# A change to a kernel

A Trainium2 kernel in raw Bass. Each change is traced through the code before it is run; then its result is given, and at the end why.

## The inputs

From the reference program:

~~~python
kernel_name = 'mk_cond_resid_d4_seqx_r2_4bebe5'
~~~

The reference program's inputs, by name, type and shape:

~~~text
x: float32 [32, 128, 2048]
cond_128: float32 [32, 128]
fside_S_0: float32 [128]
L0_cond_W0: float32 [128, 128]
L0_cond_b0: float32 [128]
L0_cond_W1: float32 [128, 128]
L0_cond_b1: float32 [128]
L0_cond_W2: float32 [128, 8]
L0_cond_b2: float32 [8]
L0_cond_weight: float32 [8, 128, 128, 1]
L0_cond_bias_k: float32 [8, 128]
L1_cond_weight: float32 [128, 32, 9]
L1_cond_c_weight: float32 [128, 128]
L2_cond_W0: float32 [128, 128]
L2_cond_b0: float32 [128]
L2_cond_W1: float32 [128, 128]
L2_cond_b1: float32 [128]
L2_cond_W2: float32 [128, 8]
L2_cond_b2: float32 [8]
L2_cond_weight: float32 [8, 128, 128, 1]
L2_cond_bias_k: float32 [8, 128]
L3_cond_W0: float32 [128, 128]
L3_cond_b0: float32 [128]
L3_cond_W1: float32 [128, 128]
L3_cond_b1: float32 [128]
L3_cond_W2: float32 [128, 8]
L3_cond_b2: float32 [8]
L3_cond_weight: float32 [8, 128, 128, 1]
L3_cond_bias_k: float32 [8, 128]
~~~

## The kernel

This version passes the check below. Parts that the changes do not touch are left out, as marked.

~~~python
import itertools
from contextlib import ExitStack
import concourse.bass as bass
from concourse import mybir
F32 = mybir.dt.float32
F32R = mybir.dt.float32r
ALU = mybir.AluOpType
ACT = mybir.ActivationFunctionType
AX_X = mybir.AxisListType.X
P = 128
B = 32
L = 2048
K = 8
PH = 4
G = 4
CG = P // G
T = L // PH
TAPS = 9
SHIFTS = 3
TAPMATS = SHIFTS * PH
# ... lines 21 to 31 stand in the diff
HALVES = 2
PER = PH // HALVES
YBUFS = 4
CONV_A = 18
LAG = 2
LAST_WAIT = 5
N_COND, N_B0, N_B1, N_W0 = 0, B, B + NL, B + 2 * NL
N_W1 = N_W0 + NL * P
N_W2 = N_W1 + NL * P
N_B2 = N_W2 + NL * K
# ... lines 42 to 49 stand in the diff
    if value > 0:
        eng.wait_ge(semaphore, value)
def cond_resid_kernel(nc, x, net, consts, mix, bias, conv, c_weight, w3, out):
    with ExitStack() as ctx:
        def sb(name, shape, dt=F32):
            return ctx.enter_context(nc.sbuf_tensor(name, shape, dt))
        def sem(name):
            return ctx.enter_context(nc.semaphore(name))
        def two(name, shape, dt=F32):
            return [sb(f"{name}{j}", shape, dt) for j in range(2)]
        x_sb = two("x_sb", [P, G, T])
        x_hi = two("x_hi", [P, PER, T], F32R)
        x_lo = two("x_lo", [P, PER, T], F32R)
        x1_hi = two("x1_hi", [P, PH, T + 2], F32R)
        x1_lo = two("x1_lo", [P, PH, T + 2], F32R)
        x2_hi = two("x2_hi", [P, G, T], F32R)
        x2_lo = two("x2_lo", [P, G, T], F32R)
        y_all = sb("y_all", [P, YBUFS, PER, T])
        a0_hi = two("a0_hi", [P, G, P], F32R)
        a0_lo = two("a0_lo", [P, G, P], F32R)
        m_hi = two("m_hi", [P, G, P], F32R)
        m_lo = two("m_lo", [P, G, P], F32R)
        a0_rep = sb("a0_rep", [P, 2, G, PAIR, P])
        m_rep = sb("m_rep", [P, 2, G, PAIR, P])
        a0_all = sb("a0_all", [P, B, P])
        m_all = sb("m_all", [P, B, P])
        conv_hi = sb("conv_hi", [P, TAPMATS, P], F32R)
        conv_lo = sb("conv_lo", [P, TAPMATS, P], F32R)
# ... lines 78 to 87 stand in the diff
        conv_f = sb("conv_f", [P, TAPMATS, P])
        cw_sb = sb("cw_sb", [P, P])
        d_sb = sb("d_sb", [P, B])
        bias_sb = sb("bias_sb", [K, NL, P])
        att3_diag = sb("att3_diag", [K, K, B])
        ones_k = sb("ones_k", [K, P])
        idle_sb = sb("idle_sb", [P, 2 * P], F32R)
        hid0 = sb("hid0", [P, NL, B])
        hid1 = sb("hid1", [P, NL, B])
        lmax = sb("lmax", [NB, 1])
        lsub = sb("lsub", [NB, K])
# ... lines 99 to 124 stand in the diff
        w1_sb = net_sb[:, N_W1:N_W1 + NL * P].rearrange("p (n m) -> p n m", n=NL)
        w2_sb = net_sb[:, N_W2:N_W2 + NL * K].rearrange("p (n k) -> p n k", n=NL)
        b2_sb, ones_sb = net_sb[0:NL, N_B2:N_B2 + K], net_sb[0:NL, N_ONES:N_ONES + NB]
        b0_sb, b1_sb = net_sb[:, N_B0:N_B0 + NL], net_sb[:, N_B1:N_B1 + NL]
        def banks(name, n):
            return ctx.enter_context(nc.psum_tensor(name, [P, n, T], F32))
# ... lines 131 to 137 stand in the diff
        bias_loaded = sem("bias_loaded")
        c_weight_loaded = sem("c_weight_loaded")
        d_ready = sem("d_ready")
        d_saved = sem("d_saved")
        d_loaded = sem("d_loaded")
        conv_loaded = sem("conv_loaded")
        e_loaded = sem("e_loaded")
        x_loaded = [sem(f"x_loaded{j}") for j in range(2)]
        x_first = [sem(f"x_first{j}") for j in range(2)]
# ... lines 147 to 151 left out
        chain = sem("chain")
        pool_chain = sem("pool_chain")
        h_made = [sem(f"h{n}_made") for n in range(2)]
        gelus = [sem(f"gelus{n}") for n in range(2)]
        logits_made = sem("logits_made")
        logits_less_max = sem("logits_less_max")
# ... lines 158 to 172 stand in the diff
        mix_out_a = sem("mix_out_a")
        c_made = sem("c_made")
        bias_out = sem("bias_out")
        c2_att_ready = sem("c2_att_ready")
        e_made = sem("e_made")
        e_out = sem("e_out")
        m_made = sem("m_made")
        m_out = sem("m_out")
# ... lines 181 to 184 left out
        x_hi_done = sem("x_hi_done")
        x_lo_done = sem("x_lo_done")
        l0_done = sem("l0_done")
        x1_hi_done = sem("x1_hi_done")
        x1_lo_done = sem("x1_lo_done")
        conv_done = sem("conv_done")
        x2_hi_done = sem("x2_hi_done")
        x2_lo_done = sem("x2_lo_done")
        y_done = sem("y_done")
        y_out = sem("y_out")
# ... lines 195 to 218 stand in the diff
            def load_half(n, h):
                sp.dma_start(x_sb[n % 2][:, PER * h:PER * (h + 1)],
                             x[n, :, PER * h:PER * (h + 1), :]).then_inc(x_first[h], DMA)
            def load(n):
                wait(sp, x_lo_done, HALVES * (n - 1))
                sp.dma_start(x_sb[n % 2][:], x[n]).then_inc(x_loaded[n % 2], DMA)
            def save(src, scratch, first, last, saved):
                sp.dma_start(scratch[first:last].rearrange("q p x -> p q x"),
                             src[:, PAIR * first:PAIR * last, :].rearrange("p (q n) m -> p q (n m)",
                                                                           n=PAIR)).then_inc(saved, DMA)
            def replicate(scratch, dst, loaded, pair, phases):
                for p in phases:
                    sp.dma_start(dst[rows(p), pair % 2].rearrange("c g n m -> c g (n m)"),
                                 scratch[pair].rearrange("(g c) x -> c g x", g=G)).then_inc(loaded[pair % 2], DMA)
            def replicate_a0(pair, phases):
                if pair < B // PAIR:
                    sp.wait_ge(a0_saved[min(pair, 1)], DMA)
                    wait(sp, a0_split, 2 * PAIR * (pair - 1))
                    replicate(a0_dram, a0_rep, a0_rep_loaded, pair, phases)
            def replicate_m(pair, phases):
                if pair < B // PAIR:
                    sp.wait_ge(m_saved[min(PAIR * pair // QUAD, 1)], DMA)
                    wait(sp, m_split, 2 * PAIR * (pair - 1))
                    replicate(m_dram, m_rep, m_rep_loaded, pair, phases)
            def store_last(p):
                k = HALVES * (B - 1) + p // PER
                if p % 2 == 0:
                    sp.wait_ge(y_out, PH * (B - 1) + p // 2 + 1)
                else:
                    sp.wait_ge(last_out, p // 2 + 1)
                sp.dma_start(out[B - 1, :, p, :], y_all[:, k % YBUFS, p % PER]).then_inc(stored[k % YBUFS], DMA)
            def store(n, h):
# ... lines 251 to 258 stand in the diff
            sp.dma_start(cw_sb[:], c_weight).then_inc(c_weight_loaded, DMA)
            for n in range(1, NL):
                sp.dma_start(mix_f[n], mix[:, n]).then_inc(mix_loaded[n], DMA)
# ... lines 262 to 281 stand in the diff
            sp.wait_ge(e_made, 1)
            sp.wait_ge(bias_out, 1)
            replicate_m(0, range(PH))
            load(3)
            sp.wait_ge(m_out, B // QUAD)
            save(m_all, m_dram, QUAD // PAIR, B // PAIR, m_saved[1])
            for n in range(B):
                part = range(PER * (n % 2), PER * (n % 2 + 1))
# ... lines 290 to 295 left out
                    store(n - 1, 1)
            for p in range(PH):
                store_last(p)
            for j in range(YBUFS):
                parts = HALVES * B // YBUFS + (j in [(HALVES * (B - 1) + h) % YBUFS for h in range(HALVES)])
                sp.wait_ge(stored[j], DMA * parts)
# ... lines 302 to 308 stand in the diff
                pe.matmul(h_ps[layer][n], w, a, start=True, stop=True).then_inc(h_made[layer], 1)
            def logits():
                pe.matmul(logits_ps[0:NB], ones_sb, b2_sb, start=True, stop=False, skip_group_check=True)
                for n in range(NL):
                    pe.wait_ge(gelus[1], n + 1)
                    mm = pe.matmul(logits_ps[rows(n)], hid1[:, n, :], w2_sb[:, n, :], start=False, stop=True,
                                   skip_group_check=True)
                mm.then_inc(logits_made, 1)
# ... lines 317 to 323 stand in the diff
                          stop=True).then_inc(att_t_made, 1)
            def fill(n):
                for _ in range(n):
                    pe.matmul(prep_ps[1][:, 0:2 * P], idle_sb[:, 0:P], idle_sb[:], start=True, stop=True)
# ... lines 328 to 357 stand in the diff
                pe.wait_ge(bias_loaded, DMA)
                pe.wait_ge(ones_set, 1)
                pe.wait_ge(att3_diag_ready, 1)
                pe.wait_ge(d_ready, 1)
                pe.matmul(c0_ps, bias_sb[:, 0, :], att_t[:, 0, :], start=True, stop=True)
                pe.matmul(att3_ps.rearrange("p k n -> p (k n)"), ones_k[:], att3_diag[:].rearrange("j k n -> j (k n)"),
                          start=True, stop=True)
                pe.matmul(c2_ps, bias_sb[:, 1, :], att_t[:, 1, :], start=True, stop=True).then_inc(c_made, 1)
            def bias_e(options):
                if 0 in options:
                    pe.wait_ge(e_loaded, DMA)
                    pe.wait_ge(c2_att_ready, 1)
                    for n in range(1, NL):
                        pe.matmul(e_ps, bias_sb[:, n, :], att_t[:, n, :], start=(n == 1), stop=False)
                for k in options:
                    mm = pe.matmul(e_ps, w3_sb[:, k, :], c2_att[:, k, :], start=False, stop=(k == K - 1))
# ... lines 374 to 392 stand in the diff
                            mm.then_inc(l0_done, 1)
                        yield
            def conv_steps(n, g):
                if n == 0 and g == 0:
# ... lines 397 to 403 stand in the diff
                for j in range(TAPMATS):
                    s, q = j // PH, j % PH
                    for w, a in ((conv_hi, x1_hi), (conv_lo, x1_hi), (conv_hi, x1_lo)):
                        mm = pe.matmul(cv_ps[:, g, :], w[rows(g), j, :], a[n % 2][rows(g), q, s:s + T],
                                       start=(i == 0), stop=(i == steps - 1))
                        i += 1
                        if i == steps:
                            mm.then_inc(conv_done, 1)
                        yield
            def out_bank(n, p):
                return (cv_ps if n == B - 1 else aux_ps)[:, p, :]
            def out_steps(n, p):
                pe.wait_ge(m_split, 2 * (n + 1))
                pe.wait_ge(x2_lo_done, PH * (n + 1))
                if n + 2 < B:
                    pe.wait_ge(x1_lo_done, PH * (n + 2) + p + 1)
                elif n + 2 == B:
                    pe.wait_ge(y_out, PH * (n - 1) + p + 1)
                i, steps = 0, 3 * G
                for g in range(G):
                    for w, a in ((m_hi, x2_hi), (m_lo, x2_hi), (m_hi, x2_lo)):
                        mm = pe.matmul(out_bank(n, p), w[n % 2][rows(p), g, :], a[n % 2][rows(p), g, :],
                                       start=(i == 0), stop=(i == steps - 1))
                        i += 1
                        if i == steps:
                            mm.then_inc(y_done, 1)
# ... lines 430 to 441 left out
                yield from conv_steps(B - 1, g)
                yield from out_steps(B - 2, g)
                for _ in range(LAST_WAIT - LAG * g):
                    yield
                yield from out_steps(B - 1, g)
            def in_turn(quads):
# ... lines 448 to 473 stand in the diff
            def gelu(layer, n):
# ... lines 475 to 498 stand in the diff
                    nc.scalar.activation(x1_hi[n % 2][:, p, 1:T + 1], aux_ps[:, p, :], ACT.Identity,
                                         bias=c0_all[:, n:n + 1]).then_inc(x1_hi_done, 1)
            def x2_out(n):
                if n == 0:
                    act.wait_ge(d_loaded, PH * DMA)
                for g in range(G):
                    act.wait_ge(conv_done, PH * n + g + 1)
                    nc.scalar.activation(x2_hi[n % 2][:, g, :], cv_ps[:, g, :], ACT.Identity,
                                         bias=d_all[:, g, n:n + 1]).then_inc(x2_hi_done, 1)
            def evacuate_y(n, phases=range(PH)):
                for p in phases:
                    k = HALVES * n + p // PER
                    if p % PER == 0:
                        wait(act, stored[k % YBUFS], DMA * (k // YBUFS))
                    act.wait_ge(y_done, PH * n + p + 1)
                    bank = cv_ps if n == B - 1 else aux_ps
                    nc.scalar.activation(y_all[:, k % YBUFS, p % PER, :], bank[:, p, :], ACT.Identity,
                                         bias=e_all[:, n:n + 1]).then_inc(y_out, 1)
# ... lines 517 to 538 stand in the diff
                    x2_out(n - 1)
                if n + 1 < B:
                    x1_out(n + 1)
                if n == 1:
                    act.wait_ge(e_out, 1)
                if 0 < n < B - 2:
# ... lines 545 to 548 left out
            evacuate_y(B - 1, range(0, PH, 2))
        @block.gpsimd
        def _(pool):
            nc.gpsimd.memset(ones_k[:], 1.0).then_inc(ones_set, 1)
            for j in range(2):
                for buf in (x1_hi[j], x1_lo[j]):
# ... lines 555 to 568 stand in the diff
                pool.wait_ge(a0_rep_loaded[pair % 2], DMA * PH * (pair // 2 + 1))
                wait(pool, l0_done, PH * (n - 1))
                nc.gpsimd.tensor_copy(a0_hi[n % 2][:], src).then_inc(a0_split, 1)
                pool.wait_ge(a0_split, 2 * n + 1)
                nc.gpsimd.tensor_tensor(a0_lo[n % 2][:], src, a0_hi[n % 2][:].bitcast(F32),
                                        ALU.subtract).then_inc(a0_split, 1)
            def split_m(n):
                pair = n // PAIR
                src = m_rep[:, pair % 2, :, n % PAIR, :]
                pool.wait_ge(m_rep_loaded[pair % 2], DMA * PH * (pair // 2 + 1))
                wait(pool, y_done, PH * (n - 1))
                nc.gpsimd.tensor_copy(m_hi[n % 2][:], src).then_inc(m_split, 1)
                pool.wait_ge(m_split, 2 * n + 1)
# ... lines 582 to 604 stand in the diff
                split_m(n)
        @block.vector
        def _(dve):
            steps = [0]
            def after(ins):
# ... lines 610 to 627 stand in the diff
                split_x_lo(n, h)
            def x1_out(n):
                for p in range(PH):
                    dve.wait_ge(x1_hi_done, PH * n + p + 1)
                    nc.vector.scalar_tensor_tensor(x1_lo[n % 2][:, p, 1:T + 1], aux_ps[:, p, :], c0_all[:, n:n + 1],
                                                   x1_hi[n % 2][:, p, 1:T + 1].bitcast(F32), ALU.add,
                                                   ALU.subtract).then_inc(x1_lo_done, 1)
            def x2_out(n):
                if n == 0:
                    dve.wait_ge(d_loaded, PH * DMA)
                for g in range(G):
                    dve.wait_ge(x2_hi_done, PH * n + g + 1)
# ... lines 640 to 703 stand in the diff
                k = HALVES * (B - 1) + p // PER
                dve.wait_ge(stored[k % YBUFS], DMA * (k // YBUFS))
                dve.wait_ge(y_done, PH * (B - 1) + p + 1)
                nc.vector.tensor_scalar(y_all[:, k % YBUFS, p % PER, :], cv_ps[:, p, :], e_all[:, B - 1:B], None,
                                        ALU.add).then_inc(last_out, 1)
_INS = ["x", "net", "consts", "mix", "bias", "conv", "c_weight", "w3"]
def kernel(**inputs):
    import numpy as np
    import concourse.bacc as bacc
    from concourse.bass_utils import run_bass_kernel_spmd
    a = {n: np.asarray(v) for n, v in inputs.items()}
    layers = ("L0", "L2", "L3")
    def stack(name, axis):
        return np.stack([a[f"{n}_cond_{name}"] for n in layers], axis=axis)
    taps = a["L1_cond_weight"].reshape(G, CG, CG, TAPS)
    conv = np.zeros((G, CG, SHIFTS, PH, PH, CG), np.float32)
    for s in range(SHIFTS):
        for q in range(PH):
            for p in range(PH):
                k = PH * (s - 1) + q - p + TAPS // 2
# ... lines 724 to 730 stand in the diff
        "net": np.concatenate([a["cond_128"].T, stack("b0", 1), stack("b1", 1), stack("W0", 1).reshape(P, NL * P),
                               stack("W1", 1).reshape(P, NL * P), stack("W2", 1).reshape(P, NL * K),
# ... lines 733 to 740 stand in the diff
        "bias": stack("bias_k", 1).reshape(K, NL * P),
        "w3": w[2].transpose(2, 0, 1).reshape(P, K * P),
        "conv": conv.reshape(P, TAPMATS, P),
        "c_weight": a["L1_cond_c_weight"].T,
    }
    nc = bacc.Bacc("TRN2", target_bir_lowering=False, num_devices=1)
    arrays, args = {}, []
    for name in _INS:
        v = np.ascontiguousarray(laid[name])
        arrays[f"in_{name}_dram"] = v
        args.append(nc.dram_tensor(f"in_{name}_dram", v.shape, mybir.dt.from_np(v.dtype), kind="ExternalInput").ap())
    args.append(nc.dram_tensor("out_dram", (B, P, PH, T), F32, kind="ExternalOutput").ap())
    cond_resid_kernel(nc, *args)
    got = run_bass_kernel_spmd(nc, [arrays], core_ids=[0]).results[0]["out_dram"]
    return np.ascontiguousarray(got.transpose(0, 1, 3, 2)).reshape(B, P, L)
~~~

## The check

Each version is built for the chip and then run in the instruction-level simulator with its race detector on. The run must end, and the outputs must be finite and agree with the reference within bounds. A version can fail by a data race, a semaphore race, a deadlock, NaN or inf, wrong values, a read of memory that it has not written, or a refusal by the build. The simulator fills memory that was never written with NaN and refuses most reads of bytes that still belong to an earlier tile. The race detector takes semaphore waits and drains, with what follows from them, as order. Queue order serves between TensorE's matmuls and transposes, except in the row-tile case below; on another engine it does not order a compute instruction's write after an earlier compute instruction's read, whatever the distance. It also counts as data races, when nothing orders them, two engines on one PSUM bank and 32-partition quadrant, reads included; two matmuls from different row tiles of one tiling mode into one bank and quadrant; and two Pool instructions in which different Q7 cores both read or both write the same 16 partitions, the cores being counted from each operand's start partition. A wait on an engine's compute instruction covers its earlier compute instructions. Most reads of SBUF or PSUM bytes last written under another tensor's name are refused, padding included.

## Change 1, to the kernel above

~~~diff
--- before.py
+++ after.py
@@ -21,11 +21,11 @@
 NL = 3
 OG = 16
 NOG = P // OG
-HO = OG // 2
-HALF_ROWS = P // 2
-ROUND = 2
-ROUNDS = NOG // ROUND
-MIXES = NL * ROUNDS
+HO = OG // G
+LANES = 4
+MIXES = NL * NOG
+BY_SCALAR = [t % 2 == 0 or t == 9 for t in range(MIXES)]
+DIAGONAL = OG * (LANES - 1) + HO
 DMA = 16
 PAIR = 2
 QUAD = 4
@@ -42,8 +42,6 @@
 N_ONES = N_B2 + K
 NB = NL * B
 NET_COLS = N_ONES + NB
-def half_rows(h):
-    return slice(HALF_ROWS * h, HALF_ROWS * (h + 1))
 def rows(g):
     return slice(CG * g, CG * (g + 1))
 def wait(eng, semaphore, value):
@@ -78,10 +76,11 @@
         c0_all = sb("c0_all", [P, B])
         d_all = sb("d_all", [P, G, B])
         e_all = sb("e_all", [P, B])
-        consts_sb = sb("consts_sb", [P, P + OG + HO + 1 + CG])
-        eye_sb, diagonal_sb = consts_sb[:, 0:P], consts_sb[:, P:P + OG]
-        mask_sb = consts_sb[:, P + OG:P + OG + HO]
-        fside_sb, eye32_sb = consts_sb[:, P + OG + HO:P + OG + HO + 1], consts_sb[:, P + OG + HO + 1:]
+        consts_sb = sb("consts_sb", [P, P + DIAGONAL + HO + 1 + CG])
+        eye_sb, diagonal_sb = consts_sb[:, 0:P], consts_sb[:, P:P + DIAGONAL]
+        mask_sb = consts_sb[:, P + DIAGONAL:P + DIAGONAL + HO]
+        fside_sb = consts_sb[:, P + DIAGONAL + HO:P + DIAGONAL + HO + 1]
+        eye32_sb = consts_sb[:, P + DIAGONAL + HO + 1:]
         a0_dram = nc.dram_tensor("a0_pairs", [B // PAIR, P, PAIR * P], F32).ap()
         d_dram = nc.dram_tensor("d_rows", [P, B], F32).ap()
         m_dram = nc.dram_tensor("m_pairs", [B // PAIR, P, PAIR * P], F32).ap()
@@ -99,26 +98,26 @@
         lexp = sb("lexp", [NB, K])
         lsum = sb("lsum", [NB, 1])
         linv = sb("linv", [NB, 1])
-        shares = sb("shares", [NB, 2, K, HO])
-        att_hi = sb("att_hi", [P, NL, B], F32R)
+        shares = sb("shares", [NB, LANES, K, HO])
+        spread = sb("spread", [P, NL, B, HO])
         att_t = sb("att_t", [K, NL, B])
         c2_sb = sb("c2_sb", [P, B])
         c2_att = sb("c2_att", [P, K, B])
-        def by_og(flat, at):
-            return flat[:, at:at + NOG * P].rearrange("p (g m) -> p g m", g=NOG)
         m_flat = m_all[:].rearrange("p n m -> p (n m)")
-        mix_f = [by_og(m_flat, NOG * P * n) for n in range(NL)]
-        mix_diagonal = [m_flat[:, NOG * P * n:NOG * P * n + NOG * (P + OG)].rearrange(
-            "p (g m) -> p g m", g=NOG)[:, :, 0:OG] for n in range(NL)]
+        mix_f, mix_diagonal = [], []
+        for flat in (m_flat[:, 0:2 * NOG * P], m_flat[:, 2 * NOG * P:], a0_rep[:].rearrange("p s g k m -> p (s g k m)")):
+            at = flat.shape[1] - NOG * P
+            mix_f.append(flat[:, at:].rearrange("p (g m) -> p g m", g=NOG))
+            mix_diagonal.append([flat[:, first - skip:first - skip + G * (P + HO)].rearrange(
+                "p (j m) -> p j m", j=G)[:, :, skip:skip + DIAGONAL]
+                for first, skip in ((at, 0), (at + G * P + LANES * OG, P + HO - DIAGONAL))])
         rep_flat = m_rep[:].rearrange("p s g k m -> p (s g k m)")
         net_sb = rep_flat[:, 0:NET_COLS]
         w3_sb = rep_flat[:, K * P:2 * K * P].rearrange("p (k m) -> p k m", k=K)
-        x2_flat = [[b[:].rearrange("p g t -> p (g t)") for b in pair] for pair in (x2_hi, x2_lo)]
-        mix_parts = [[by_og(x2_flat[half][n // 2], NOG * P * (n % 2)) for half in range(2)] for n in range(NL)]
-        def by_batch(flat, at):
-            return flat[:, at:at + B * HO].rearrange("p (b o) -> p b o", b=B)
-        spread = [[by_batch(b[:].rearrange("p j m -> p (j m)"), 0) for b in (conv_hi, conv_lo)]]
-        spread += [[by_batch(x2_flat[half][1], NOG * P + B * HO * n) for half in range(2)] for n in range(NL - 1)]
+        def x_parts(n, h):
+            if n == 1:
+                return x2_hi[1][:, PER * h:PER * (h + 1)], x2_lo[1][:, PER * h:PER * (h + 1)]
+            return x_hi[h][:], x_lo[h][:]
         a23_all = [y_all[:].rearrange("p s q t -> p (s q t)").rearrange("p (n m) -> p n m", n=B), m_all]
         cond_sb = net_sb[:, N_COND:N_COND + B]
         w0_sb = net_sb[:, N_W0:N_W0 + NL * P].rearrange("p (n m) -> p n m", n=NL)
@@ -131,7 +130,6 @@
         cv_ps = banks("cv_ps", G)
         aux_ps = banks("aux_ps", G)
         net_loaded = sem("net_loaded")
-        net1_loaded = sem("net1_loaded")
         net2_loaded = sem("net2_loaded")
         consts_loaded = sem("consts_loaded")
         mix_loaded = [sem(f"mix_loaded{n}") for n in range(NL)]
@@ -158,15 +156,12 @@
         exp_done = sem("exp_done")
         shares_ready = sem("shares_ready")
         att_made = sem("att_made")
-        att_split = sem("att_split")
         ones_set = sem("ones_set")
         idle_set = sem("idle_set")
         att3_diag_ready = sem("att3_diag_ready")
         att_t_made = sem("att_t_made")
         att_t_ready = sem("att_t_ready")
-        spread_hi = [sem(f"spread_hi{n}") for n in range(NL)]
-        spread_lo = [sem(f"spread_lo{n}") for n in range(NL)]
-        mix_split = [sem(f"mix_split{n}") for n in range(NL)]
+        spread_ready = sem("spread_ready")
         mix_made = sem("mix_made")
         mix_eyed = [sem(f"mix_eyed{n}") for n in range(NL)]
         mix_out_v = sem("mix_out_v")
@@ -195,24 +190,22 @@
         last_out = sem("last_out")
         prep_ps = [cv_ps[:, 2, :], cv_ps[:, 3, :], cv_ps[:, 0, :], cv_ps[:, 1, :]]
         RING = len(prep_ps)
-        MIX_RING = 3
-        def mix_bank(n, half):
-            return (*prep_ps, aux_ps[:, 2, :], aux_ps[:, 3, :])[2 * (n % MIX_RING) + half]
-        def mix_columns(n, half):
-            layer, j = n // ROUNDS, ROUND * OG * (n % ROUNDS)
+        mix_ps = [*prep_ps, aux_ps[:, 2, :], aux_ps[:, 3, :], aux_ps[:, 0, :]]
+        MIX_RING = len(mix_ps)
+        def mix_bank(t):
+            return mix_ps[t % MIX_RING].rearrange("p (j b o) -> p b j o", j=G, b=B)
+        def mix_columns(t):
+            layer, u = t // NOG, t % NOG
             to = a0_all if layer == 0 else a23_all[layer - 1]
-            return to[:, :, j:j + ROUND * OG].rearrange("p b (g h o) -> p h g b o", g=ROUND, h=2)[:, half]
+            return to[:, :, OG * u:OG * (u + 1)].rearrange("p b (j o) -> p b j o", j=G)
+        def mix_taken(t):
+            return mix_out_a if BY_SCALAR[t] else mix_out_v, sum(by == BY_SCALAR[t] for by in BY_SCALAR[:t + 1])
         h_ps = [[cv_ps[:, h, 0:B]] + [aux_ps[:, 2 * h + n, 0:B] for n in range(NL - 1)] for h in range(2)]
         logits_ps = cv_ps[:, 2, 0:K]
-        d_ps = aux_ps[:, 1, 128:128 + B]
-        c2_ps = aux_ps[:, 1, 256 + B:256 + 2 * B]
-        att3_ps = aux_ps[:, 0, 256:256 + K * B].rearrange("p (k n) -> p k n", k=K)
-        c0_ps = aux_ps[:, 1, 256:256 + B]
         att_ps = aux_ps[:, 0, 0:NB].rearrange("p (n b) -> p n b", b=B)
-        att_lo_ps = aux_ps[:, 0, 128:128 + NB].rearrange("p (n b) -> p n b", b=B)
         att_t_ps = aux_ps[0:K, 1, 0:NB].rearrange("k (n b) -> k n b", b=B)
-        QUAD_RING = RING - 1
-        e_ps = prep_ps[QUAD_RING][:, 0:B]
+        c0_ps, d_ps, c2_ps, e_ps = (aux_ps[:, 1, P + B * i:P + B * (i + 1)] for i in range(4))
+        att3_ps = aux_ps[:, 1, 2 * P:2 * P + K * B].rearrange("p (k n) -> p k n", k=K)
         block = ctx.enter_context(nc.Block())
         @block.sync
         def _(sp):
@@ -251,8 +244,7 @@
                 k = HALVES * n + h
                 sp.wait_ge(y_out, PH * n + PER * (h + 1))
                 sp.dma_start(out[n, :, PER * h:PER * (h + 1), :], y_all[:, k % YBUFS]).then_inc(stored[k % YBUFS], DMA)
-            sp.dma_start(net_sb[:, :N_W0 + P], net[:, :N_W0 + P]).then_inc(net_loaded, DMA)
-            sp.dma_start(net_sb[:, N_W0 + P:N_W1], net[:, N_W0 + P:N_W1]).then_inc(net1_loaded, DMA)
+            sp.dma_start(net_sb[:, :N_W1], net[:, :N_W1]).then_inc(net_loaded, DMA)
             sp.dma_start(net_sb[:, N_W1:], net[:, N_W1:]).then_inc(net2_loaded, DMA)
             sp.dma_start(mix_f[0], mix[:, 0]).then_inc(mix_loaded[0], DMA)
             sp.dma_start(consts_sb[:], consts).then_inc(consts_loaded, DMA)
@@ -262,20 +254,21 @@
             sp.dma_start(bias_sb[:], bias.rearrange("k (n m) -> k n m", n=NL)).then_inc(bias_loaded, DMA)
             load_half(0, 0)
             load_half(0, 1)
+            sp.dma_start(w3_sb, w3.rearrange("p (k m) -> p k m", k=K)).then_inc(e_loaded, DMA)
             sp.dma_start(conv_f[:], conv).then_inc(conv_loaded, DMA)
-            sp.dma_start(w3_sb, w3.rearrange("p (k m) -> p k m", k=K)).then_inc(e_loaded, DMA)
-            sp.wait_ge(mix_out_v, ROUNDS)
-            sp.wait_ge(mix_out_a, ROUNDS)
+            sp.wait_ge(d_ready, 1)
+            sp.dma_start(d_dram, d_sb[:]).then_inc(d_saved, DMA)
+            sp.wait_ge(*mix_taken(NOG - 2))
+            sp.wait_ge(*mix_taken(NOG - 1))
             save(a0_all, a0_dram, 0, 1, a0_saved[0])
             replicate_a0(0, range(PH))
             load(1)
-            sp.wait_ge(d_ready, 1)
-            sp.dma_start(d_dram, d_sb[:]).then_inc(d_saved, DMA)
             save(a0_all, a0_dram, 1, B // PAIR, a0_saved[1])
             load(2)
             sp.wait_ge(d_saved, DMA)
             for p in range(PH):
                 sp.dma_start(d_all[rows(p)], d_dram.rearrange("(g c) b -> c g b", g=G)).then_inc(d_loaded, DMA)
+            sp.wait_ge(mix_made, MIXES)
             replicate_a0(1, range(PH))
             sp.wait_ge(m_out, 1)
             save(m_all, m_dram, 0, QUAD // PAIR, m_saved[0])
@@ -302,7 +295,7 @@
         @block.tensor
         def _(pe):
             def hidden(layer, n):
-                pe.wait_ge(net2_loaded if layer else net1_loaded if n else net_loaded, DMA)
+                pe.wait_ge(net2_loaded if layer else net_loaded, DMA)
                 if layer:
                     pe.wait_ge(gelus[0], n + 1)
                 w, a = (w1_sb[:, n, :], hid0[:, n, :]) if layer else (w0_sb[:, n, :], cond_sb)
@@ -317,7 +310,7 @@
             def attention():
                 pe.wait_ge(consts_loaded, DMA)
                 pe.wait_ge(shares_ready, 1)
-                pe.matmul(att_ps.rearrange("p n b -> p (n b)"), shares[:].rearrange("q h k o -> q (h k o)"),
+                pe.matmul(att_ps.rearrange("p n b -> p (n b)"), shares[:].rearrange("q c k o -> q (c k o)"),
                           eye_sb[0:NB, 0:NB], start=True, stop=True).then_inc(att_made, 1)
                 bias_d()
                 pe.matmul(att_t_ps.rearrange("k n b -> k (n b)"), shares[:, 0, :, 0], eye_sb[0:NB, 0:NB], start=True,
@@ -328,30 +321,29 @@
             def bias_d():
                 pe.wait_ge(c_weight_loaded, DMA)
                 pe.matmul(d_ps, cw_sb[:], cond_sb, start=True, stop=True)
-            def mixture(n):
-                layer, j = n // ROUNDS, n % ROUNDS
-                wait(pe, mix_out_v, n + 1 - MIX_RING)
-                wait(pe, mix_out_a, n + 1 - MIX_RING)
-                (w_hi, w_lo), (a_hi, a_lo) = mix_parts[layer], spread[layer]
-                for k, (w, a) in enumerate(((w_hi, a_hi), (w_lo, a_hi), (w_hi, a_lo))):
-                    if j == 0:
-                        pe.wait_ge(mix_split[layer], min(k, 1) + 1)
-                        pe.wait_ge((spread_hi, spread_lo)[k // 2][layer], 1)
-                    for i in range(ROUND):
-                        for h in range(2):
-                            mm = pe.matmul(mix_bank(n, h)[:, B * HO * i:B * HO * (i + 1)],
-                                           w[half_rows(h), ROUND * j + i, :],
-                                           a[half_rows(h)].rearrange("p b o -> p (b o)"), start=(k == 0 and i == 0),
-                                           stop=(k == 2), skip_group_check=True)
-                mm.then_inc(mix_made, 1)
+            def mixtures(first):
+                layer, h = first // NOG, first % NOG // LANES
+                pe.wait_ge(mix_eyed[layer], 2)
+                pe.wait_ge(spread_ready, layer + 1)
+                for j in range(G):
+                    for c in range(LANES):
+                        t = first + c
+                        if j == 0 and MIX_RING <= t:
+                            pe.wait_ge(*mix_taken(t - MIX_RING))
+                        elif j == 0 and t == MIX_RING - 1:
+                            pe.wait_ge(spread_ready, NL)
+                        mm = pe.matmul(mix_ps[t % MIX_RING][:, P * j:P * (j + 1)], mix_f[layer][rows(c), G * h + j, :],
+                                       spread[rows(c), layer].rearrange("p b o -> p (b o)"), start=True, stop=True)
+                        if j == G - 1:
+                            mm.then_inc(mix_made, 1)
             def quad_product(m):
                 if m == 0:
-                    pe.wait_ge(mix_out_v, MIXES)
-                    pe.wait_ge(mix_out_a, MIXES)
-                wait(pe, m_out, m + 1 - QUAD_RING)
+                    pe.wait_ge(*mix_taken(MIXES - 2))
+                    pe.wait_ge(*mix_taken(MIXES - 1))
+                wait(pe, m_out, m + 1 - RING)
                 for k in range(QUAD):
                     n = QUAD * m + k
-                    mm = pe.matmul(prep_ps[m % QUAD_RING][:, P * k:P * (k + 1)], a23_all[0][:, n, :],
+                    mm = pe.matmul(prep_ps[m % RING][:, P * k:P * (k + 1)], a23_all[0][:, n, :],
                                    a23_all[1][:, n, :], start=True, stop=True)
                 mm.then_inc(m_made, 1)
             def biases():
@@ -374,19 +366,19 @@
                 return mm
             def layer0_steps(n, p):
                 if n == 0 and p == 0:
-                    pe.wait_ge(spread_lo[NL - 1], 1)
-                    pe.wait_ge(att_t_ready, 1)
-                    pe.wait_ge(c2_att_ready, 1)
-                    pe.wait_ge(bias_out, 1)
+                    pe.wait_ge(e_out, 1)
                 pe.wait_ge(a0_split, 2 * (n + 1))
                 wait(pe, y_out, PH * (n - 3) + p + 1)
+                if n == 1:
+                    pe.wait_ge(x1_lo_done, p + 1)
                 i, steps = 0, 3 * G
                 for g in range(G):
                     h = g // PER
                     if g % PER == 0:
                         pe.wait_ge(x_lo_done, HALVES * n + h + 1)
-                    for w, a in ((a0_hi, x_hi), (a0_lo, x_hi), (a0_hi, x_lo)):
-                        mm = pe.matmul(aux_ps[:, p, :], w[n % 2][rows(p), g, :], a[h][rows(p), g % PER, :],
+                    hi, lo = x_parts(n, h)
+                    for w, a in ((a0_hi, hi), (a0_lo, hi), (a0_hi, lo)):
+                        mm = pe.matmul(aux_ps[:, p, :], w[n % 2][rows(p), g, :], a[rows(p), g % PER, :],
                                        start=(i == 0), stop=(i == steps - 1))
                         i += 1
                         if i == steps:
@@ -397,7 +389,6 @@
                     pe.wait_ge(conv_split, 2)
                     pe.wait_ge(zero_cols, 4)
                     pe.wait_ge(m_out, B // QUAD)
-                    pe.wait_ge(e_out, 1)
                 pe.wait_ge(x1_lo_done, PH * (n + 1))
                 wait(pe, x2_lo_done, PH * (n - 1) + g + 1)
                 i, steps = 0, 3 * TAPMATS
@@ -448,26 +439,28 @@
                 while sum([next(q, True) is None for q in quads]):
                     pass
             pe.wait_ge(idle_set, 1)
-            fill(8)
+            fill(7)
             for n in range(NL):
                 hidden(0, n)
             for n in range(NL):
                 hidden(1, n)
             logits()
-            fill(7)
+            fill(8)
             attention()
-            for n in range(MIXES):
-                mixture(n)
+            mixtures(0)
+            mixtures(LANES)
             biases()
+            mixtures(2 * LANES)
+            mixtures(3 * LANES)
+            mixtures(4 * LANES)
+            bias_e(range(0, 4))
+            mixtures(5 * LANES)
+            bias_e(range(4, K)).then_inc(e_made, 1)
             for m in range(4):
                 quad_product(m)
-            bias_e(range(0, 4))
             in_turn([layer0_steps(0, p) for p in range(PH)])
-            quad_product(4)
-            quad_product(5)
-            bias_e(range(4, K)).then_inc(e_made, 1)
-            quad_product(6)
-            quad_product(7)
+            for m in range(4, B // QUAD):
+                quad_product(m)
             in_turn([lane(g) for g in range(G)])
         @block.scalar
         def _(act):
@@ -475,24 +468,19 @@
                 bias, to = ((b0_sb, hid0), (b1_sb, hid1))[layer]
                 act.wait_ge(h_made[layer], n + 1)
                 nc.scalar.activation(to[:, n, :], h_ps[layer][n], ACT.Gelu, bias=bias[:, n:n + 1]).then_inc(gelus[layer], 1)
-            def mix_evacuate(n):
-                act.wait_ge(mix_made, n + 1)
-                nc.scalar.activation(mix_columns(n, 1),
-                                     mix_bank(n, 1).rearrange("p (g b o) -> p g b o", g=ROUND, b=B),
-                                     ACT.Identity).then_inc(mix_out_a, 1)
+            def mix_evacuate(t):
+                act.wait_ge(mix_made, t + 1)
+                nc.scalar.activation(mix_columns(t), mix_bank(t), ACT.Identity).then_inc(mix_out_a, 1)
             for layer in range(2):
                 for n in range(NL):
                     gelu(layer, n)
             act.wait_ge(logits_less_max, 1)
             nc.scalar.activation(lexp[:], lsub[:], ACT.Exp, accum_out=lsum[:]).then_inc(exp_done, 1)
-            def split_x_hi(n, h):
-                act.wait_ge((x_loaded[1] if n else x_first[h]), DMA)
-                wait(act, l0_done, PH * n)
-                wait(act, x_hi_done, (HALVES * n + h) * n)
-                nc.scalar.activation(x_hi[h][:], x_sb[n][:, PER * h:PER * (h + 1)], ACT.Identity).then_inc(x_hi_done, 1)
-            def split_mix_hi(n):
-                act.wait_ge(mix_eyed[n], 1)
-                nc.scalar.activation(mix_parts[n][0], mix_f[n], ACT.Identity).then_inc(mix_split[n], 1)
+            def split_second_x_hi(h):
+                act.wait_ge(x_loaded[1], DMA)
+                act.wait_ge(x_hi_done, HALVES + h)
+                nc.scalar.activation(x_parts(1, h)[0], x_sb[1][:, PER * h:PER * (h + 1)],
+                                     ACT.Identity).then_inc(x_hi_done, 1)
             def x1_out(n, phases=range(PH)):
                 for p in phases:
                     act.wait_ge(l0_done, PH * n + p + 1)
@@ -517,22 +505,19 @@
             def m_evacuate(m):
                 act.wait_ge(m_made, m + 1)
                 nc.scalar.activation(m_all[:, QUAD * m:QUAD * (m + 1), :].rearrange("p n m -> p (n m)"),
-                                     prep_ps[m % QUAD_RING], ACT.Identity).then_inc(m_out, 1)
-            split_mix_hi(1)
-            split_mix_hi(2)
-            for n in range(MIXES):
-                mix_evacuate(n)
-            split_x_hi(0, 0)
-            split_x_hi(0, 1)
-            for m in range(4):
-                m_evacuate(m)
+                                     prep_ps[m % RING], ACT.Identity).then_inc(m_out, 1)
+            for t in range(MIXES):
+                if BY_SCALAR[t]:
+                    mix_evacuate(t)
+            m_evacuate(0)
+            split_second_x_hi(0)
+            m_evacuate(1)
+            split_second_x_hi(1)
+            m_evacuate(2)
+            m_evacuate(3)
             act.wait_ge(bias_out, 1)
-            x1_out(0, range(0, PER))
-            m_evacuate(4)
-            x1_out(0, range(PER, PH))
-            m_evacuate(5)
-            split_x_hi(1, 1)
-            for m in range(6, B // QUAD):
+            x1_out(0)
+            for m in range(4, B // QUAD):
                 m_evacuate(m)
             for n in range(B):
                 if 0 < n:
@@ -555,14 +540,15 @@
                     nc.gpsimd.memset(buf[:, :, 0:T + 2:T + 1].bitcast(F32), 0.0).then_inc(zero_cols, 1)
             def add_identity(n):
                 pool.wait_ge(mix_loaded[n], DMA)
-                nc.gpsimd.tensor_tensor(mix_diagonal[n], mix_diagonal[n],
-                                        diagonal_sb.unsqueeze(1).to_broadcast([P, NOG, OG]),
-                                        ALU.add).then_inc(mix_eyed[n], 1)
-            def split_mix_lo(n):
-                pool.wait_ge(mix_eyed[n], 1)
-                pool.wait_ge(mix_split[n], 1)
-                nc.gpsimd.tensor_tensor(mix_parts[n][1], mix_f[n], mix_parts[n][0].bitcast(F32),
-                                        ALU.subtract).then_inc(mix_split[n], 1)
+                for diagonal in mix_diagonal[n]:
+                    nc.gpsimd.tensor_tensor(diagonal, diagonal, diagonal_sb.unsqueeze(1).to_broadcast([P, G, DIAGONAL]),
+                                            ALU.add).then_inc(mix_eyed[n], 1)
+            def split_first_x(h):
+                pool.wait_ge(x_first[h], DMA)
+                src, (hi, lo) = x_sb[0][:, PER * h:PER * (h + 1)], x_parts(0, h)
+                nc.gpsimd.tensor_copy(hi, src).then_inc(x_hi_done, 1)
+                pool.wait_ge(x_hi_done, h + 1)
+                nc.gpsimd.tensor_tensor(lo, src, hi.bitcast(F32), ALU.subtract).then_inc(x_lo_done, 1)
             def split_a0(n):
                 pair = n // PAIR
                 src = a0_rep[:, pair % 2, :, n % PAIR, :]
@@ -582,23 +568,21 @@
                 nc.gpsimd.tensor_tensor(m_lo[n % 2][:], src, m_hi[n % 2][:].bitcast(F32),
                                         ALU.subtract).then_inc(m_split, 1)
             pool.wait_ge(consts_loaded, DMA)
-            add_identity(0)
-            split_mix_lo(0)
-            add_identity(1)
-            add_identity(2)
-            split_mix_lo(1)
-            split_mix_lo(2)
+            pool.wait_ge(shares_ready, 1)
+            for n in range(1, NL):
+                add_identity(n)
+            for h in range(HALVES):
+                split_first_x(h)
+            split_a0(0)
+            split_a0(1)
             pool.wait_ge(conv_loaded, DMA)
             for q in range(PH):
                 centre = conv_f[:, PH + q, rows(q)]
                 nc.gpsimd.tensor_tensor(centre, centre, eye32_sb, ALU.add).then_inc(pool_chain, 1)
             pool.wait_ge(pool_chain, PH)
-            pool.wait_ge(mix_made, ROUNDS)
             nc.gpsimd.tensor_copy(conv_hi[:], conv_f[:]).then_inc(conv_split, 1)
             pool.wait_ge(conv_split, 1)
             nc.gpsimd.tensor_tensor(conv_lo[:], conv_f[:], conv_hi[:].bitcast(F32), ALU.subtract).then_inc(conv_split, 1)
-            split_a0(0)
-            split_a0(1)
             for n in range(B):
                 if n + 2 < B:
                     split_a0(n + 2)
@@ -610,18 +594,19 @@
                 steps[0] += 1
                 ins.then_inc(chain, 1)
                 dve.wait_ge(chain, steps[0])
-            def mix_evacuate(n):
-                dve.wait_ge(mix_made, n + 1)
-                nc.vector.tensor_copy(mix_columns(n, 0),
-                                      mix_bank(n, 0).rearrange("p (g b o) -> p g b o", g=ROUND,
-                                                               b=B)).then_inc(mix_out_v, 1)
+            def mix_evacuate(t):
+                dve.wait_ge(mix_made, t + 1)
+                nc.vector.tensor_copy(mix_columns(t), mix_bank(t)).then_inc(mix_out_v, 1)
             def split_x_lo(n, h):
                 dve.wait_ge(x_hi_done, HALVES * n + h + 1)
-                nc.vector.tensor_tensor(x_lo[h][:], x_sb[n % 2][:, PER * h:PER * (h + 1)], x_hi[h][:].bitcast(F32),
+                wait(dve, x_lo_done, (HALVES + h) * (n == 1))
+                hi, lo = x_parts(n, h)
+                nc.vector.tensor_tensor(lo, x_sb[n % 2][:, PER * h:PER * (h + 1)], hi.bitcast(F32),
                                         ALU.subtract).then_inc(x_lo_done, 1)
             def split_x_hi(n, h):
                 dve.wait_ge(x_loaded[n % 2], DMA * ((n + 1) // 2 if n % 2 else n // 2))
-                wait(dve, l0_done, PH * n)
+                wait(dve, l0_done, PH * (n if n > 2 else 1))
+                dve.wait_ge(x_hi_done, HALVES * n + h)
                 nc.vector.tensor_copy(x_hi[h][:], x_sb[n % 2][:, PER * h:PER * (h + 1)]).then_inc(x_hi_done, 1)
             def split_x(n, h):
                 split_x_hi(n, h)
@@ -640,64 +625,57 @@
                     nc.vector.scalar_tensor_tensor(x2_lo[n % 2][:, g, :], cv_ps[:, g, :], d_all[:, g, n:n + 1],
                                                    x2_hi[n % 2][:, g, :].bitcast(F32), ALU.add,
                                                    ALU.subtract).then_inc(x2_lo_done, 1)
-            def spread_part(layer, half):
-                src = (att_ps, att_lo_ps)[half][:, layer, :]
-                nc.vector.tensor_tensor(spread[layer][half], src.unsqueeze(2).to_broadcast([P, B, HO]),
-                                        mask_sb.unsqueeze(1).to_broadcast([P, B, HO]),
-                                        ALU.mult).then_inc((spread_hi, spread_lo)[half][layer], 1)
+            def spread_shares(layer):
+                nc.vector.tensor_tensor(spread[:, layer], att_ps[:, layer, :].unsqueeze(2).to_broadcast([P, B, HO]),
+                                        mask_sb.unsqueeze(1).to_broadcast([P, B, HO]), ALU.mult).then_inc(spread_ready, 1)
             nc.vector.memset(idle_sb[:].bitcast(F32), 0.0).then_inc(idle_set, 1)
             dve.wait_ge(logits_made, 1)
             after(nc.vector.tensor_reduce(lmax[:], logits_ps[0:NB], AX_X, ALU.max))
             nc.vector.tensor_tensor(lsub[:], logits_ps[0:NB], lmax[:].to_broadcast([NB, K]),
                                     ALU.subtract).then_inc(logits_less_max, 1)
-            dve.wait_ge(mix_eyed[0], 1)
-            nc.vector.tensor_copy(mix_parts[0][0], mix_f[0]).then_inc(mix_split[0], 1)
+            dve.wait_ge(consts_loaded, DMA)
+            dve.wait_ge(mix_loaded[0], DMA)
+            for diagonal in mix_diagonal[0]:
+                nc.vector.tensor_tensor(diagonal, diagonal, diagonal_sb.unsqueeze(1).to_broadcast([P, G, DIAGONAL]),
+                                        ALU.add).then_inc(mix_eyed[0], 1)
             dve.wait_ge(exp_done, 1)
             after(nc.vector.reciprocal(linv[:], lsum[:]))
-            nc.vector.tensor_scalar(shares[:], lexp[:].unsqueeze(1).unsqueeze(3).to_broadcast([NB, 2, K, HO]), linv[:],
+            nc.vector.tensor_scalar(shares[:], lexp[:].unsqueeze(1).unsqueeze(3).to_broadcast([NB, LANES, K, HO]), linv[:],
                                     None, ALU.mult).then_inc(shares_ready, 1)
-            dve.wait_ge(consts_loaded, DMA)
             dve.wait_ge(att_made, 1)
-            spread_part(0, 0)
-            nc.vector.tensor_copy(att_hi[:], att_ps).then_inc(att_split, 1)
-            dve.wait_ge(att_split, 1)
-            nc.vector.tensor_tensor(att_lo_ps, att_ps, att_hi[:].bitcast(F32), ALU.subtract).then_inc(att_split, 1)
-            dve.wait_ge(att_split, 2)
-            spread_part(0, 1)
-            spread_part(1, 0)
-            spread_part(1, 1)
+            for layer in range(NL):
+                spread_shares(layer)
             dve.wait_ge(att_t_made, 1)
             nc.vector.tensor_copy(att_t[:], att_t_ps).then_inc(att_t_ready, 1)
             nc.vector.tensor_tensor(att3_diag[:], att_t_ps[:, 2, :].unsqueeze(1).to_broadcast([K, K, B]),
                                     eye_sb[0:K, 0:K].unsqueeze(2).to_broadcast([K, K, B]),
                                     ALU.mult).then_inc(att3_diag_ready, 1)
             nc.vector.tensor_scalar(d_sb[:], d_ps, fside_sb, None, ALU.add).then_inc(d_ready, 1)
-            mix_evacuate(0)
-            spread_part(2, 0)
-            mix_evacuate(1)
-            spread_part(2, 1)
-            for n in range(2, MIXES):
-                mix_evacuate(n)
-            split_x_lo(0, 0)
-            split_x_lo(0, 1)
+            for t in range(2 * LANES):
+                if not BY_SCALAR[t]:
+                    mix_evacuate(t)
             dve.wait_ge(c_made, 1)
             nc.vector.tensor_copy(c0_all[:], c0_ps).then_inc(bias_out, 1)
             after(nc.vector.tensor_copy(c2_sb[:], c2_ps))
             nc.vector.tensor_tensor(c2_att[:], att3_ps, c2_sb[:].unsqueeze(1).to_broadcast([P, K, B]),
                                     ALU.mult).then_inc(c2_att_ready, 1)
-            split_x_hi(1, 0)
+            for t in range(2 * LANES, MIXES):
+                if not BY_SCALAR[t]:
+                    mix_evacuate(t)
+            dve.wait_ge(e_made, 1)
+            nc.vector.tensor_copy(e_all[:], e_ps).then_inc(e_out, 1)
+            split_x_lo(1, 0)
+            split_x_lo(1, 1)
             dve.wait_ge(bias_out, 1)
             x1_out(0)
-            split_x_lo(1, 0)
-            split_x_lo(1, 1)
-            dve.wait_ge(e_made, 1)
-            nc.vector.tensor_copy(e_all[:], e_ps).then_inc(e_out, 1)
+            split_x(2, 0)
+            split_x(2, 1)
             for n in range(B + 1):
                 if 0 < n:
                     x2_out(n - 1)
                 if n + 1 < B:
                     x1_out(n + 1)
-                if n + 2 < B:
+                if 2 < n + 2 < B:
                     split_x(n + 2, 0)
                     split_x(n + 2, 1)
             for p in range(1, PH, 2):
@@ -724,7 +702,7 @@
                 if 0 <= k < TAPS:
                     conv[:, :, s, q, p, :] = taps[:, :, :, k].transpose(0, 2, 1)
     def by_columns(m):
-        return m.reshape(K, NOG, 2, HO, P).transpose(2, 0, 3, 1, 4).reshape(P, NOG, P)
+        return m.reshape(K, 2, LANES, G, HO, P).transpose(2, 0, 4, 1, 3, 5).reshape(P, NOG, P)
     w = [a[f"{n}_cond_weight"][..., 0] for n in layers]
     laid = {
         "x": a["x"].reshape(B, G, CG, T, PH).transpose(0, 4, 2, 1, 3).reshape(B, P, G, T),
@@ -733,8 +711,9 @@
                                np.concatenate([np.concatenate([stack("b2", 0), np.eye(NL, dtype=np.float32).repeat(B, 1)],
                                                               axis=1),
                                                np.zeros((P - NL, K + NB), np.float32)])], axis=1),
-        "consts": np.concatenate([np.eye(P, dtype=np.float32), np.eye(OG, dtype=np.float32).reshape(2, 1, HO, OG).repeat(K, 1).reshape(P, OG),
-                                  np.tile(np.eye(HO, dtype=np.float32), (2 * K, 1)),
+        "consts": np.concatenate([np.eye(P, dtype=np.float32), np.eye(LANES * OG, DIAGONAL, dtype=np.float32).reshape(
+                                      LANES, 1, OG, DIAGONAL)[:, :, :HO].repeat(K, 1).reshape(P, DIAGONAL),
+                                  np.tile(np.eye(HO, dtype=np.float32), (LANES * K, 1)),
                                   a["fside_S_0"].reshape(P, 1),
                                   np.tile(np.eye(CG, dtype=np.float32), (G, 1))], axis=1),
         "mix": np.stack([by_columns(w[0]), by_columns(w[1].transpose(0, 2, 1)), by_columns(w[2])], axis=1),
~~~

### Trace

1. The hunks, in order.
- Constants: HO = 16//4 = 4, LANES = 4, MIXES = 24, `BY_SCALAR`, DIAGONAL = 52. `half_rows` goes.
- `consts_sb` widens from 185 to 217 columns.
- `shares` becomes [NB,4,8,4], `spread` becomes its own F32 tile, and `att_hi` goes. `mix_f` and `mix_diagonal` move to m_all and a0_rep, and `x_parts` puts batch 1 in x2_hi[1]/x2_lo[1].
- Semaphores: net1_loaded, att_split, spread_hi/lo and mix_split go, and spread_ready comes.
- PSUM: seven `mix_ps` banks; c0, d, c2, e and att3 all sit in aux 1.
- SP order, the PE mixtures, the layer 0 waits, ACT evacuation, Pool splitting, DVE order, and host layouts of mix and consts change.

2. Do the weight layouts agree? The host index is out = 64h+16c+4j+o, transposed to row 32c+4k+o and block 4h+j. PE uses `mix_f[layer][rows(c), G * h + j, :]` and t = first+c, so u = 4h+c. `mix_columns` writes 16u+4j+o, the same number. First trip, t=0, j=0: columns 0..3. Middle, t=9: layer 1, u=1, columns 16..31. Last, t=23: layer 2, u=7, j=3 gives 124..127. They agree.

3. Does the identity land right, and in bounds? at = 1024 for all three 2048-column views. Half 0 reads 528 columns in rows of 132, so block j starts at 128j+4j, and the constant has its one at 16c+o (at most 51). Half 1 has first = at+576, skip = 80, and element at+576+132j+i; the slice ends at at-relative 496+528 = 1024, exactly the end. The host constant eye(64,52), cut to four rows per lane and repeated over K, has shape 128 by 52. The mask is eye(4) tiled 32 times, 128 rows. Closed.

4. Does any view destroy weights still needed? Layer 2 results go to `a23_all[1]` = m_all, over mix_f[0] and mix_f[1]. The first such write is t=16, behind `act.wait_ge(mix_made, t + 1)` = 17. The increments come at j==3 in t order, and the Trainium skill (TensorE page) states that matmuls complete in program order, so all layer 0 and 1 reads are over. mix_f[2] is a0_rep[:,1]. `replicate_a0(0, ...)` writes only a0_rep[:,0]; `replicate_a0(1, ...)` stands behind `sp.wait_ge(mix_made, MIXES)`. Layer 1 writes y_all, next overwritten long after the quad products. Closed.

5. PSUM ring. BY_SCALAR holds 13 tiles for ACT and 11 for DVE. t=6 uses aux 0, where att_ps was; PE first waits spread_ready 3. t=7 waits mix_taken(0) = (mix_out_a,1). t=8 waits mix_out_v 1. t=9 waits taken(2) = mix_out_a 2. t=23 waits taken(16): even tiles 0..16 plus t=9, value 10. Every awaited tile is of an earlier group, so no cycle. Could different row tiles share a bank? Within one j the four lanes have distinct banks, and t and t-7 are separated by the evacuation. Each matmul is start and stop, so a bank's bit clearing harms no sum, as the PSUM page of the Trainium skill says only bits are cleared.

6. aux 1 layout: att_t 0..95, c0 128, d 160, c2 192, e 224..255, att3 256..511. Does any PE write meet a DVE read? `biases` waits d_ready, after the att_t and d reads. `bias_e` waits c2_att_ready, after the c0, c2 and att3 reads. The e sum spans mixtures(20), but no mixture uses aux 1, so its bits survive. `layer0_steps(0,0)` is the first generator and waits e_out, given after DVE reads e_ps. The other aux and cv banks are free once `quad_product(0)` waits mix_taken(22) and (23), totals 13 and 11. Disjoint in time.

7. Quad ring of four: m=4 reuses prep_ps[0] with m_out 1. ACT evacuates 0..3 before x1_out(0), so PE can run layer 0 and then products 4..7. conv still waits m_out 8.

8. x_hi_done and x_lo_done now come from several engines. Pool makes hi 1, 2 and lo 1, 2. ACT waits 2 and 3, making 3 and 4. DVE for n=2 waits `HALVES * n + h` = 4, then 5. For lo, DVE on batch 1 waits 2 and 3 first. Each increment is ordered after the previous engine's. load(2) needs lo 2 and load(3) needs lo 4; neither can be met early.

9. Buffer reuse for x. Batch 2 writes x_hi[h] after l0_done 4, enough because batch 1 lives in x2_hi[1]. Batch 3 waits 12, which covers batch 2. x2_out(1) overwrites x2_hi[1] after conv_done 5; conv of batch 1 needs x1_lo_done 8, hence all of layer 0 batch 1. Batch 1's aux write has the added `x1_lo_done, p + 1`. No overlap remains.

10. Could the start deadlock? SP waits d_ready only after issuing net, consts, mix, c_weight, x halves, w3 and conv. Pool waits shares_ready, which needs none of Pool's later work; ones_k is set first. DVE evacuates t=1,3,5,7, then waits c_made; PE's biases follow mixtures(4) and need d_ready. Of the evacuations, PE's t=8 waits only for DVE's t=1. DVE then clears the odd tiles before e_made. split_a0(0) needs replicate_a0(0), whose waits are mix_out_a 4 and mix_out_v 4. Then layer 0 gets e_out, a0_split 2 and x_lo_done 2. It runs.

11. Removed waits: Pool's mix_made before conv_hi went with the alias of spread in conv_hi/conv_lo; spread is separate now. layer0's waits on bias_out and c2_att_ready are covered by the later DVE increment e_out. w3 sits in m_rep 1024..2047 and net ends at 934; replicate_m still follows e_made.

12. Space in bytes: the large tiles come to 198,784, the small ones to about 10,800, together 209,584 before padding against about 212,800. About 3.2 KB remain, so it fits.

13. Legality: mixture operands are F32 [32,128] each, starting at partitions 0, 32, 64, 96. The evacuation patterns are [128,32,4,4] on both sides, with 4-byte elements. Pool touches no PSUM. x2_hi and x2_lo are F32R, as the layer 0 product needs. `spread[:, layer]` is written before spread_ready layer+1.

14. No fault was found. The riskiest new access is the layer 2 evacuation over mix_f in m_all, closed by `mix_made` t+1; next is the aux 0 reuse at t=6, closed by spread_ready NL. The lane order is left out, but its waits are visible. The forecast is a pass.

Verdict before the run: it passes the check (chance of passing: 85 in 100).

### Result

The version failed with a data race.

~~~text
PsumBankConflict: PSUM bank conflict (core 0): PE WRITE(aux_ps) and the earlier Activation READ(aux_ps) both use PSUM bank 4, partitions 0-31, and nothing orders them: the earlier instruction is Activation instruction #35 and engine PE is only synchronized with Activation instructions through #34.
Prior Instruction I-9647 : ACT Activation wait:S[l0_done]>=5 out=[dt.float32r@x1_hi1_set+1:[[2056, 128], [1, 512]]] in=[dt.float32@aux_ps_set:[[2048, 128], [1, 512]], dt.float32@c0_all_set+1:[[32, 128], [1, 1]], 1, 0] func=ActivationFunctionType.Identity  update:S[x1_hi_done]++1
Current Instruction I-1019 :  PE Matmult wait:S[x_lo_done]>=5 out=[dt.float32@aux_ps_set:[[2048, 128], [1, 512]]] in=[dt.float32r@x_hi0_set:[[1024, 32], [1, 512]], dt.float32r@a0_hi0_set:[[512, 32], [1, 128]]] start_tensor_calc=True stop_tensor_calc=False tile_size=(32, 128) tile_position=(0, 0) 
~~~

## Trying a fix

PE's matmul waits x_lo_done 5, so it is phase 0 of batch 2 in `layer0_steps`. It writes bank 4 (`aux_ps[:, 0, :]`) with nothing that orders it after ACT #35, which waits l0_done 5 and reads batch 1 there in `x1_out(1)`. Before the change DVE ran `split_x(2, 0)` after `x1_out(1)`, so x_lo_done 5 implied x1_lo_done 8. The change hoists both batch 2 splits above the loop, and x_lo_done 5 then implies only batch 0's evacuation. The y_out wait is not positive at n = 2, and the added x1_lo_done wait serves n = 1 alone; step 9 missed this. PE needs x1_lo_done 4 + p + 1, for all four phases. From n = 3 on, y_out covers it through `out_steps`' x1_lo_done wait. Waiting in PE keeps the hoisted splits.

~~~diff
--- before.py
+++ after.py
@@ -370,6 +370,6 @@
                 pe.wait_ge(a0_split, 2 * (n + 1))
                 wait(pe, y_out, PH * (n - 3) + p + 1)
-                if n == 1:
-                    pe.wait_ge(x1_lo_done, p + 1)
+                if n in (1, 2):
+                    pe.wait_ge(x1_lo_done, PH * (n - 1) + p + 1)
                 i, steps = 0, 3 * G
                 for g in range(G):
~~~

Each x1_lo_done increment follows ACT's x1_hi_done and DVE's own read, so counts 5 to 8 free the four banks for batch 2. A deadlock is unlikely: the old x_lo_done 5 already implied x1_lo_done 8, and neither `x1_out(1)` nor the splits before it need batch 2's layer 0. No space is added. The main risk is a later fault in the reordered start that this race hid. Chance of passing: 86 in 100.

The patched version passed the check.

The run confirms that waiting for batch 1's two reads of each `aux_ps` bank closes the race without a deadlock; the patched version was not run on a chip. The patch cures the fault and asks for no more than phase p's own evacuation. It gives up the overlap of batch 2's first write with reads still open, and keeps the hoisted splits. Moving `split_x(2, 0)` and `split_x(2, 1)` back behind `x1_out(1)` would also serve, but would undo part of the change.

## Why change 1 failed

The deciding rule is the check's: two engines on one PSUM bank and 32-partition quadrant need semaphore order. What protected these lines before was DVE's program order. The other wait left at n = 2, `a0_split` 6, follows on Pool `l0_done` 4 and the load counted by `a0_rep_loaded`, and neither covers ACT's read of batch 1. The order of the lanes on PE stands in left-out lines; that no earlier wait there covers this read is taken from the message, which has PE synchronized with ACT only through #34.

A chip could be harmed too: the Trainium skill's PSUM page gives `PSUM_COLLISION` with wrong read data, and an early write destroys the unread product.

The trace in hindsight. The forecast of a pass was wrong. Step 9 ended with "No overlap remains" after testing the `x_hi`/`x2_hi` reuse and, for `aux_ps`, only batch 1: "Batch 1's aux write has the added `x1_lo_done, p + 1`". It did not ask what covered batch 2.

Step 8 did run n=2 through the `x_hi_done` counts, but asked only whether increments were ordered, not what `x_lo_done` 5 had implied for `aux_ps`. No step treated the hoisted splits as a lost order. Step 14 repeated the miss by naming the evacuation into `m_all` and aux 0 at t=6 as the riskiest accesses.

The printed DVE tail shows the new order, and evaluating the `y_out` wait at n=2 gives no wait. The guard for n=1 was a cue to put the same question for n=2.

Step 10 also says DVE clears "the odd tiles"; t=9 goes to ACT.

To carry over. When a change hoists a producer whose semaphore another engine waits on, list which earlier reads and writes, on that queue or waited for by it, the count used to imply, and check each affected trip for a wait that still covers them, especially early trips where a ring wait evaluates to zero or less.
